# A change to a kernel

A Trainium2 kernel in raw Bass. Each change is traced through the code before it is run; then its result is given, and at the end why.

## The inputs

From the reference program:

~~~python
kernel_name = 'mk_adaln_ffn_d2_seqx_r8_31f2a5'
~~~

The reference program's inputs, by name, type and shape:

~~~text
x: float32 [4, 256, 256]
fside_BxSxS_0: float32 [4, 256, 256]
cond_512: float32 [4, 64]
L0_cond_w: float32 [256]
L0_cond_u: float32 [256]
L0_ffn_ln_w: float32 [256]
L0_ffn_ff_ln_w: float32 [256]
L0_ffn_wq: float32 [256, 2048]
L0_ffn_wk: float32 [256, 512]
L0_ffn_wv: float32 [256, 512]
L0_ffn_wo: float32 [2048, 256]
L0_ffn_gate_w: float32 [256, 8]
L0_ffn_w1: float32 [8, 256, 896]
L0_ffn_w3: float32 [8, 256, 896]
L0_ffn_w2: float32 [8, 896, 256]
L1_cond_w: float32 [256]
L1_cond_u: float32 [256]
L1_ffn_w_gate: float32 [704, 256]
L1_ffn_w_up: float32 [704, 256]
L1_ffn_w_down: float32 [256, 704]
L1_ffn_up_reorder_index: int32 [256]
L1_ffn_down_reorder_index: int32 [704]
~~~

## The kernel

This version passes the check below. Parts that the changes do not touch are left out, as marked.

~~~python
import numpy as np
import concourse.bass as bass
from concourse import mybir
from contextlib import ExitStack
F32 = mybir.dt.float32
F16 = mybir.dt.float16
I32 = mybir.dt.int32
U32 = mybir.dt.uint32
ALU = mybir.AluOpType
ACT = mybir.ActivationFunctionType
AX = mybir.AxisListType
P = 128
B, S, D = 4, 256, 256
TT = S // P
NT = B * TT
C = D // P
H, KVH, HD = 16, 4, 128
NE, FF = 8, 896
FC = FF // P
FA, FB = 4 * P, FF - 4 * P
MT = 2 * B * S // P + NE - 1
SLOTS = MT * P
WUP = C * FF * 2
WDOWN = FC * D
RING = 3
SLOTS_UP = 3
INTER = 704
# ... lines 28 to 33 stand in the diff
PAIR = 2 * S
KU = 2 * KVH
QU = 2 * H
LAG = 6
SCALE = float(HD) ** -0.5
BLK = 3 * P
# ... lines 40 to 42 left out
GROUPS = ((0, 1), (1, 1), (2, 2), (4, 2), (6, 2))
def constants():
# ... lines 45 to 48 left out
    rope = np.stack([np.concatenate([cos, cos]), np.concatenate([-sin, sin])], 1) / WS
    diag = np.where(np.arange(P)[None, :] > np.arange(P)[:, None], -1e38, 0.0)
    mask = np.concatenate([diag, np.zeros((P, P)), diag], 1)
    before = (np.arange(P)[:, None] < np.arange(P)[None, :]).astype(np.float32)
    iota = np.tile(np.arange(NE, dtype=np.float32), (P, 1))
    tiles = np.tile(np.arange(MT, dtype=np.float32), (P, 1))
    lane = np.tile(np.arange(P, dtype=np.float32), (P, 1))
    token = np.arange(NT)[None, :] * P + np.arange(P)[:, None]
    consts = np.concatenate([np.eye(P), mask, before, np.ones((P, P)), iota, tiles, lane, token, rope.reshape(P, -1)], 1)
    return np.ascontiguousarray(consts, dtype=np.float32)
def build(nc, t, out):
    ctx = ExitStack()
    with ctx:
        def sb(name, shape, dt=F32):
            return ctx.enter_context(nc.sbuf_tensor(name, shape, dt))
        def sem(name):
            return ctx.enter_context(nc.semaphore(name))
        def cut(region, offset, count, dt=F32):
            v = region[:, offset:offset + count]
            return v if dt == F32 else v.bitcast(dt)
        CN = P + BLK + P + P + NE + MT + P + NT + 2 * S
        con = sb("con", [P, CN])
        ident = con[:, 0:P]
        mask = con[:, P:P + BLK]
        before = con[:, P + BLK:2 * P + BLK]
# ... lines 74 to 76 left out
        iota_t = con[:, o + NE:o + NE + MT]
# ... lines 78 to 84 left out
        wreg = sb("wreg", [P, RING * (WUP + WDOWN) + 512])
        stage = cut(wreg, 0, stage_words).rearrange("p (c n) -> p c n", c=C)
        stage_wo = cut(wreg, 0, H * D).rearrange("p (h n) -> p h n", h=H)
        qkv16 = cut(wreg, stage_words, C * QKV, F16).rearrange("p (s c n) -> p s c n", s=2, c=C)
        wo16 = cut(wreg, 2 * stage_words, H * D, F16).rearrange("p (s h n) -> p s h n", s=2, h=H)
        up_w = [cut(wreg, RING * WDOWN + k * WUP, WUP).rearrange("p (m c n) -> p m c n", m=2, c=C) for k in range(SLOTS_UP)]
        breg = sb("breg", [P, 3 * 2 * PAIR + 2 * 4 * BLK])
        t1, t2, qr = (cut(breg, k * 2 * PAIR, 2 * PAIR).rearrange("p (k n) -> p k n", k=2) for k in range(3))
        pr = cut(breg, 6 * PAIR, 4 * BLK).rearrange("p (k b n) -> p k b n", k=2, b=2)
        pT = cut(breg, 6 * PAIR + 4 * BLK, 4 * BLK, F16).rearrange("p (k s b n) -> p k s b n", k=2, s=2, b=2)
        areg = sb("areg", [P, 4096 + 4096 + 2048 + 8192])
        kT = cut(areg, 0, 4096).rearrange("p (h n) -> p h n", h=KVH)
        v16 = cut(areg, 4096, 4096, F16).rearrange("p (s i n) -> p s i n", s=2, i=NT)
        hT = cut(areg, 8192, 2048, F16).rearrange("p (s c n) -> p s c n", s=2, c=C)
        oT = cut(areg, 10240, 1024, F16).rearrange("p (k s n) -> p k s n", k=2, s=2)
        f_tok = cut(areg, 0, 2048).rearrange("p (b i n) -> p b i n", b=B, i=TT)
        xn = cut(areg, 2048, 512)
        sg = cut(areg, 2560, 2048).rearrange("p (b n) -> p b n", b=B)
        def two_rows(offset, sets=1):
            v = cut(areg, offset, sets * 1024)
            return v.rearrange("p (q k n) -> p q k n", q=sets, k=2) if sets > 1 else v.rearrange("p (k n) -> p k n", k=2)
        def recurrence_buffers(base):
            return (two_rows(base, 2), two_rows(base + 2048, 2), two_rows(base + 4096), two_rows(base + 5120),
                    cut(areg, base + 6144, 512))
        cond_buf = (recurrence_buffers(10240), recurrence_buffers(6912))
        x_in = sb("x_in", [P, B, TT * D])
        xs = [cut(areg, at, D) for at in (0, D, 13568, 13568 + D)]
        xsT = cut(areg, 512, 2 * D).rearrange("p (k n) -> p k n", k=2)
        inner = cut(areg, 1024, FF)
        hhT = [cut(areg, at, FF, F16).rearrange("p (s c n) -> p s c n", s=2, c=FC) for at in (1920, 2816)]
        w2s = [[cut(region, at, FC * D // 2, F16).rearrange("p (c n) -> p c n", c=FC) for region, at in parts]
               for parts in (((areg, 4224), (areg, 5120)), ((areg, 6016), (breg, 5120)))]
# ... lines 117 to 123 stand in the diff
        qtT = [cut(areg, at, NI * P // 2, F16).rearrange("p (c n) -> p c n", c=NI) for at in (5216, 6240)]
        yo = cut(areg, 5728, 2 * D).rearrange("p (k n) -> p k n", k=2)
        xsig, xmix = (cut(breg, k * NT * D, NT * D).rearrange("p (i n) -> p i n", i=NT) for k in range(2))
        xval, xraised, xgrid = (cut(breg, 2 * NT * D + k * 2 * D, 2 * D).rearrange("p (i n) -> p i n", i=2) for k in range(3))
        gate0, gate1, tval0, tval1, tsc0, tsc1, tra0, tra1, tgrid = (cut(areg, 8832 + k * INTER, INTER) for k in range(9))
        tscaled, traised = (tsc0, tsc1), (tra0, tra1)
        gates, tvals = (gate0, gate1), (tval0, tval1)
        x0 = sb("x0", [P, NT, D])
        ratio1 = sb("ratio1", [P, NT, D])
        fT = ratio1[:, :, :].rearrange("p (b i) n -> p b (i n)", b=B)
        x1 = x0
        wln = sb("wln", [P, C])
        ffln = sb("ffln", [P, D])
        wu = sb("wu", [P, 4, C])
        cond = sb("cond", [P, B, 64])
        tf = sb("tf", [P, 6, B])
        dec = sb("dec", [P, 2, 2, C])
        decay = sb("decay", [P, 2, C, B])
        gate_w = sb("gate_w", [P, C, NE])
        mx = sb("mx", [P, 2, 4])
        sums = sb("sums", [P, 2, 2, 4])
        nhalf = sb("nhalf", [P, 4])
        ssq = sb("ssq", [P, 3, NT])
        srow = cut(areg, 14240, 2 * INTER + D)
        q1w = cut(areg, 15904, C * INTER, F16).rearrange("p (m c n) -> p m c n", m=2, c=C)
# ... lines 149 to 154 stand in the diff
        fold = [cut(breg, m * 2048, C * INTER).rearrange("p (c n) -> p c n", c=C) for m in range(2)]
        w_up = sb("w_up", [P, C * INTER])
        w_fold = [cut(region, 0, C * INTER, F16).rearrange("p (s c n) -> p s c n", s=2, c=C)
                  for region in (x_in.rearrange("p b n -> p (b n)"), w_up)]
        wmax = sb("wmax", [P, NI])
        winv = sb("winv", [P, NI])
        wscale = sb("wscale", [P, 3, NI])
        didx = sb("didx", [IQ, NI], I32)
# ... lines 163 to 165 left out
        pt2 = ctx.enter_context(nc.psum_tensor("pt2", [P, 2, 512], F32))
        po = ctx.enter_context(nc.psum_tensor("po", [P, 512], F32))
        pw = ctx.enter_context(nc.psum_tensor("pw", [P, 512], F32))
        rt = sb("rt", [P, 14, NT * NE])
        prefix = sb("prefix", [P, 4, NT * NE // 2 + (NT + 1) * NE])
# ... lines 171 to 176 left out
        gts = rt[:, 12, :].rearrange("p (k n) -> p k n", n=NT)
        ex8 = rt[:, 13, :].rearrange("p (k n) -> p k n", n=NE)
        exi = sb("exi", [P, 2, NE], I32)
        slotf = sb("slotf", [P, 2, NT])
        sloti = sb("sloti", [P, 2, NT], I32)
        cmp = sb("cmp", [P, MT * NE])
        tmap = sb("tmap", [P, 1, MT])
        tmi = sb("tmi", [1, MT], I32)
        endi = sb("endi", [1, NE], I32)
        identb = sb("identb", [P, P], F16)
        zeros = sb("zeros", [P, P], F16)
        rs = sb("rs", [P, 10, NT])
# ... lines 189 to 194 stand in the diff
        names = (
            "ident_in con_in par_in norm_in qkv_in wo_in didx_in rows_in h2_out scale_out scale_in "
            "act_link dve_link pool_link dve_paused "
            "fT_done fT_copied kmin_ready ek_ready e_ready tfsum tf_exp dec_exp sg_exp ku_ready uexp_ready u_ready u_used "
            "ratT_ready rat_done x0_ready ssq_ready rstd_ready xn_ready hTp_done hi_done hlo_done "
            "qkvhi_done qkvlo_done wohi_done wolo_done proj_done rope_done swap_done sin_done radd_done v_done vhi_done vlo_done "
# ... lines 201 to 211 stand in the diff
        s_x = [sem(f"x_in{b}") for b in range(B)]
        s_w = [sem(f"w_in{k}") for k in range(RING)]
        s_u = [sem(f"up_in{k}") for k in range(SLOTS_UP)]
        s_xs = [sem(f"xs_in{k}") for k in range(4)]
        s_y = [sem(f"y_out{k}") for k in range(2)]
        s_g = [sem(f"gather_in{k}") for k in range(len(GROUPS))]
# ... lines 218 to 221 left out
        def load_up(eng, n):
# ... lines 223 to 226 left out
            for m, name in enumerate(("L0_ffn_w1", "L0_ffn_w3")):
                eng.dma_start(up_w[k][:, m], t[name][bass.ds(e, 1)].rearrange("e (c p) n -> p (e c) n", p=P)).then_inc(s_u[k], 16)
# ... lines 229 to 232 left out
        def shifted_keys(engine, U, l, b):
            for c in range(C):
                last = engine.tensor_scalar(U[:, 1, c * S:(c + 1) * S], fT[:, b, c * S:(c + 1) * S], wu[:, 2 * l + 1, c:c + 1], 30.0,
                                            ALU.add, ALU.min)
            last.then_inc(s["ku_ready"], 1)
        @block.sync
        def _(sp):
            sp.dma_start(ident, t["consts"][:, 0:P]).then_inc(s["ident_in"], 16)
            sp.dma_start(cond[:, :, :], t["cond_512"].rearrange("(a b) n -> a b n", a=1).to_broadcast([P, B, 64]))\
# ... lines 242 to 250 left out
            sp.dma_start(ffln[:, :], t["L0_ffn_ff_ln_w"].rearrange("(a n) -> a n", a=1).to_broadcast([P, D]))\
# ... lines 252 to 309 left out
        def _(pe):
# ... lines 311 to 387 left out
            def prob_transposes(u, buf):
# ... lines 389 to 391 left out
                for b in range(2):
                    for k in range(3):
                        last = nc.tensor.transpose(pt2[:, b, k * P:(k + 1) * P], pr[:, buf, b, k * P:(k + 1) * P], ident)
# ... lines 395 to 439 left out
            def step(u, parity):
# ... lines 441 to 445 left out
                if u in (1, 2):
                    keep_clock(pw[:, :], 4)
# ... lines 448 to 464 left out
            nc.tensor.matmul(po[:, 128:128 + NT * NE], before, MK, start=True, stop=True)
            nc.tensor.matmul(po[:, 256:256 + NT * NE], ones, MK, start=True, stop=True).then_inc(s["rank_done"], 1)
            for k in range(2 * NT):
                if k % NT == 0:
# ... lines 469 to 474 stand in the diff
                for c in range(C):
                    last = nc.tensor.transpose(bank[:, D + c * P:D + (c + 1) * P],
                                               cond_buf[1][4][:, c * S + i * P:c * S + (i + 1) * P], ident)
                if i == TT - 1:
                    last.then_inc(s["rat_done"], 1)
                return last
            def weight_piece(m, kc, half, bank):
                pe.wait_ge(s["rq_ready"], m + 1)
                for j in range(NI // 2):
                    c = half * (NI // 2) + j
                    last = nc.tensor.transpose(bank[:, D:].bitcast(F16)[:, j * IQ:(j + 1) * IQ],
# ... lines 486 to 488 left out
            def down_piece(hc, half, bank):
                pe.wait_ge(s["rq_ready"], 3)
                for j in range(NI // 2):
                    c = half * (NI // 2) + j
                    last = nc.tensor.transpose(bank[0:IQ, D:].bitcast(F16)[:, j * P:(j + 1) * P],
# ... lines 494 to 503 left out
            def up(n, parity, part):
                first, count = (0, FA // P) if part == 0 else (FA // P, FB // P)
# ... lines 506 to 508 left out
                for m in range(2):
                    bank = up_pair(n, part)[:, m, :]
                    for j in range(count):
                        at = (first + j) * P
# ... lines 513 to 516 left out
            def down(n, parity, piece=None):
                pe.wait_ge(s["inner_low"], 2 * n + 2)
                pe.wait_ge(s["w2lo_done"], n + 1)
                if not isinstance(n, int) or n >= 1:
                    pe.wait_ge(s["y_copied"], n)
                if piece:
                    piece(pw)
                for c in range(FC):
                    last = split_products(pw[:, 0:D], lambda a: hhT[parity][:, a, c, :], lambda a: w2s[parity][a][:, c, :], c == 0, c == FC - 1)
                last.then_inc(s["down_done"], 1)
            pe.wait_ge(s["tmap_ready"], 1)
            pe.wait_ge(s["identb_ready"], 1)
            pe.sem_inc(s["down_done"], 1)
            x_transposes(0, 0)
            x_slot, y_slot = side_pieces(ratio_piece, weight_piece, down_piece)
            for n in range(MT + 1):
                parity = n % 2
# ... lines 534 to 539 stand in the diff
                elif n < MT:
                    pe.wait_ge(s["xT_copied"], MT)
                    ratio_piece(B - 1, 0, po).then_inc(s["xT_done"], 1)
                if n < MT:
                    up(n, parity, 1)
                if n >= 1:
                    down(n - 1, 1 - parity, y_slot.get(n))
            def quantised_transposes(i):
                group = [g for g, (first, count) in enumerate(GROUPS) if first <= i < first + count][0]
                pe.wait_ge(s["qx_ready"], group + 1)
                if i >= 1:
                    pe.wait_ge(s["qxT_copied"], i)
                else:
                    pe.wait_ge(s["xT_copied"], MT)
                for c in range(C):
                    last = nc.tensor.transpose(po[:, :].bitcast(F16)[:, c * P:(c + 1) * P], qx[:, i // 2 % 2, i % 2, c * P:(c + 1) * P], identb[:, :])
                last.then_inc(s["qxT_done"], 1)
            def first_products(i, m):
# ... lines 558 to 563 left out
                last.then_inc(s["gatep_done" if m == 0 else "upp_done"], 1)
            def gate_products(i):
                pe.wait_ge(s["qxT_copied"], i + 1)
                if i >= 1:
                    pe.wait_ge(s["gate_ready"], i)
# ... lines 569 to 571 left out
            def up_products(i):
                if i >= 1:
                    pe.wait_ge(s["inner_ready"], i)
                first_products(i, 1)
            def inner_transposes(i):
# ... lines 577 to 581 left out
                for c in range(NI):
                    last = nc.tensor.transpose(pt2[0:IQ, 0, :].bitcast(F16)[:, c * P:(c + 1) * P], qt[:, c * IQ:(c + 1) * IQ], identb[:, :])
                last.then_inc(s["qtT_done"], 1)
            def down_quantised(i):
# ... lines 586 to 588 left out
                else:
                    pe.wait_ge(s["y_copied"], MT)
                for c in range(NI):
                    last = nc.tensor.matmul(pw[:, 0:D], qtT[i % 2][0:IQ, c, :], q1d[0:IQ, c, :], start=c == 0, stop=c == NI - 1)
                last.then_inc(s["dn_done"], 1)
            pe.wait_ge(s["rq_copied"], 3)
# ... lines 595 to 601 stand in the diff
            quantised_transposes(1)
            up_products(0)
            gate_products(1)
            up_products(1)
            keep_clock(pt2[:, 1, :], 10)
            inner_transposes(0)
            keep_clock(pt2[:, 1, :], 16)
# ... lines 609 to 612 left out
            for i in range(3, NT):
# ... lines 614 to 619 left out
                keep_clock(pt2[:, 1, :], 2)
            inner_transposes(NT - 2)
            down_quantised(NT - 3)
            keep_clock(pt2[:, 1, :], 3)
            down_quantised(NT - 2)
            inner_transposes(NT - 1)
            keep_clock(pt2[:, 1, :], 4)
            down_quantised(NT - 1)
        @block.scalar
        def _(act):
            links = [0]
            def link(ins):
                links[0] += 1
                ins.then_inc(s["act_link"], 1)
                act.wait_ge(s["act_link"], links[0])
# ... lines 635 to 639 left out
            def exponential_of_keys(n, parity, bufs):
                E = bufs[0][:, parity]
                first = bufs is cond_buf[0]
                act.wait_ge(s["kmin_ready" if first else "ku_ready"], n + 1)
# ... lines 644 to 655 left out
            nc.scalar.activation(tf[:, 1, :], tf[:, 0, :], ACT.Exp, scale=-1.0).then_inc(s["tf_exp"], 1)
            link(nc.scalar.activation(dec[:, 0, :, :], wu[:, 0:4:2, :], ACT.Exp))
            nc.scalar.activation(dec[:, 1, :, :], dec[:, 0, :, :], ACT.Exp, scale=-1.0).then_inc(s["dec_exp"], 1)
# ... lines 659 to 665 left out
            def split_high():
                act.wait_ge(s["qkv_in"], 48)
                for c in range(C):
                    for q in range(2):
                        nc.scalar.activation(qkv16[:, 0, c, 0:20 * HD].rearrange("p (h q i) -> p h q i", q=2, i=HD // 2)[:, :, q, :],
                                             stage[:, c, q:20 * HD:2].rearrange("p (h i) -> p h i", i=HD // 2), ACT.Copy, scale=WS)
                nc.scalar.activation(qkv16[:, 0, :, 20 * HD:], stage[:, :, 20 * HD:], ACT.Copy, scale=WS).then_inc(s["qkvhi_done"], 1)
# ... lines 673 to 678 left out
            def normalise_rows(b):
# ... lines 680 to 682 left out
                for i in range(TT):
                    k = b * TT + i
                    last = nc.scalar.activation(xn[:, i * D:(i + 1) * D], x0[:, k, :], ACT.Copy, scale=ssq[:, 2, k:k + 1])
# ... lines 686 to 720 left out
            def pT_high(u, parity):
# ... lines 722 to 724 left out
                nc.scalar.copy(pT[:, parity, 0], pt2[:, :, 0:BLK]).then_inc(s["pThi_done"], 1)
# ... lines 726 to 730 left out
            for n in range(KU):
                swap_halves(n, pb[n % 2], n % 2)
                act.wait_ge(s["v_done"], n + 1)
                nc.scalar.copy(v16[:, 0, n, :], (po, pw)[n % 2][:, :]).then_inc(s["vhi_done"], 1)
            def wo_high(u):
                hs = slice(u * 4, u * 4 + 4)
                act.wait_ge(s["wo_in"], 16)
                nc.scalar.activation(wo16[:, 0, hs], stage_wo[:, hs], ACT.Copy, scale=WS).then_inc(s["wohi_done"], 1)
# ... lines 739 to 770 left out
            nc.scalar.activation(gts[:, :, 1], gts[:, :, 0], ACT.Exp).then_inc(s["ge_ready"], 1)
            def ratio_piece(b, i, bank):
                last = nc.scalar.copy(ratio1[:, bass.ds(b * TT + i, 1), :], bank[:, D:].rearrange("p (a n) -> p a n", a=1))
                if i == TT - 1:
                    last.then_inc(s["ratio1_copied"], 1)
            def weight_piece(m, kc, half, bank):
                w = INTER // 2
                last = nc.scalar.copy(q1w[:, bass.ds(m, 1), kc, half * w:(half + 1) * w],
                                      bank[:, D:D + w // 2].bitcast(F16).rearrange("p (a n) -> p a n", a=1))
                if (kc, half) == (1, 1):
                    last.then_inc(s["rq_copied"], 1)
            def down_piece(hc, half, bank):
                last = nc.scalar.copy(q1d[0:IQ, half * (NI // 2):(half + 1) * (NI // 2), hc * P:(hc + 1) * P],
                                      bank[0:IQ, D:].bitcast(F16).rearrange("p (c n) -> p c n", c=NI // 2))
# ... lines 785 to 796 left out
            def w2_high(n, parity):
                e = act.value_load(tmi[0:1, bass.ds(n, 1)], min_val=0, max_val=NE - 1)
# ... lines 799 to 801 left out
                nc.scalar.activation(w2s[parity][0].rearrange("p c n -> p (c n)"),
                                     wreg[:, bass.ds((e % RING) * WDOWN, WDOWN)], ACT.Copy, scale=WS).then_inc(s["w2hi_done"], 1)
            def inner_high(n, parity, part):
                lo, hi = (0, FA) if part == 0 else (FA, FF)
                act.wait_ge(s["inner_a_done" if part == 0 else "inner_b_done"], n + 1)
                if n >= 2:
                    act.wait_ge(s["down_done"], n)
                nc.scalar.copy(hhT[parity][:, 0, lo // P:hi // P, :], inner[:, lo:hi].rearrange("p (c n) -> p c n", n=P))\
# ... lines 810 to 815 stand in the diff
                nc.scalar.activation(w_fold[m][:, 0], fold[m], ACT.Copy, scale=WS).then_inc(s["fold_high"], 1)
            exponentials_at = {1: 0, 6: 1, 9: 2, 15: 3}
            for n in range(MT + 1):
                parity = n % 2
# ... lines 820 to 840 left out
                        load_up(act, n + SLOTS_UP)
                    inner_high(n, parity, 1)
                if n >= 1:
                    act.wait_ge(s["down_done"], n + 1)
# ... lines 845 to 858 stand in the diff
                if i >= 2:
                    act.wait_ge(s["upp_done"], i - 1)
                nc.scalar.copy(qxT[:, i % 2], po[:, 0:P].bitcast(F16).rearrange("p (c n) -> p c n", c=C)).then_inc(s["qxT_copied"], 1)
            def scaled_input(g):
                act.wait_ge(s["xinv_ready"], g + 1)
                if g >= 1:
                    act.wait_ge(s["qx_ready"], g)
                first, count = GROUPS[g]
                for k in range(count):
                    i = first + k
                    nc.scalar.activation(xval[:, k, :], xmix[:, i, :], ACT.Copy, scale=rs[:, 4, i:i + 1])
                    last = nc.scalar.activation(xraised[:, k, :], xmix[:, i, :], ACT.Copy, scale=rs[:, 5, i:i + 1])
                last.then_inc(s["xscaled_ready"], 1)
            def gate_of_tile(i):
                act.wait_ge(s["gatep_done"], i + 1)
                group = [g for g, (first, count) in enumerate(GROUPS) if first <= i < first + count][0]
                act.wait_ge(s["xout_ready"], group + 1)
                if i >= 2:
                    act.wait_ge(s["inner_ready"], i - 1)
                nc.scalar.activation(gates[i % 2].rearrange("p (k n) -> p k n", k=2), sc2[:, :, 0:IH], ACT.Silu,
                                     scale=rs[:, 3, i:i + 1]).then_inc(s["gate_ready"], 1)
            def scaled_inner(i):
# ... lines 881 to 883 left out
                nc.scalar.activation(tscaled[i % 2], tvals[i % 2], ACT.Copy, scale=rs[:, 8, i:i + 1])
                nc.scalar.activation(traised[i % 2], tvals[i % 2], ACT.Copy, scale=rs[:, 9, i:i + 1]).then_inc(s["scaled_ready"], 1)
            def copy_qtT(i):
# ... lines 887 to 889 left out
                nc.scalar.copy(qtT[i % 2][0:IQ, :, :], pt2[0:IQ, 0, :].bitcast(F16).rearrange("p (c n) -> p c n", c=NI)).then_inc(s["qtT_copied"], 1)
# ... lines 891 to 924 left out
        def _(dve):
            links = [0]
            V = nc.vector
            def link(ins):
                links[0] += 1
                ins.then_inc(s["dve_link"], 1)
                dve.wait_ge(s["dve_link"], links[0])
# ... lines 932 to 939 left out
            V.tensor_reduce(out=tf[:, 0, :], in_=cond[:, :, :], axis=AX.X, op=ALU.add).then_inc(s["tfsum"], 1)
            dve.wait_ge(s["tf_exp"], 1)
            link(V.tensor_scalar(tf[:, 2, :], tf[:, 1, :], 1.0, None, ALU.add))
# ... lines 943 to 967 left out
            def mixing_ratio(b):
# ... lines 969 to 973 left out
                V.tensor_tensor(fwd[:, :, :], fwd[:, :, :], U2[:, b % 2], ALU.add).then_inc(s["u_used"], 1)
# ... lines 975 to 1014 left out
            V.scalar_tensor_tensor(qkv16[:, 1, :, (H + KVH) * HD:], stage[:, :, (H + KVH) * HD:], WS, qkv16[:, 0, :, (H + KVH) * HD:],
                                   ALU.mult, ALU.subtract).then_inc(s["qkvlo_done"], 1)
# ... lines 1017 to 1026 left out
            def times_sin(n):
                dve.wait_ge(s["swap_done"], n + 1)
                V.tensor_tensor(batches_of(t2[:, n % 2, :]), batches_of(t2[:, n % 2, :]),
                                rope_sin.rearrange("p (a n) -> p a n", a=1).to_broadcast([P, 2, S]), ALU.mult).then_inc(s["sin_done"], 1)
            def v_low(i):
                dve.wait_ge(s["vhi_done"], i + 1)
                V.tensor_tensor(v16[:, 1, i, :], (po, pw)[i % 2][:, :], v16[:, 0, i, :], ALU.subtract).then_inc(s["vlo_done"], 1)
# ... lines 1034 to 1053 left out
            def row_max(u, parity):
# ... lines 1055 to 1058 left out
                for b in range(2):
                    for qb in range(2):
                        o, w = (0, P) if qb == 0 else (P, 2 * P)
                        k = 2 * b + qb
                        last = V.tensor_tensor_reduce(out=pr[:, parity, b, o:o + w], in0=sc2[:, b, o:o + w], in1=mask[:, o:o + w],
                                                      scale=-SCALE, scalar=3e38, op0=ALU.add, op1=ALU.min,
                                                      accum_out=mx[:, parity, k:k + 1])
                last.then_inc(s["max_done"], 1)
            def pT_low(u, parity):
                dve.wait_ge(s["pThi_done"], u + 1)
                V.tensor_tensor(pT[:, parity, 1], pt2[:, :, 0:BLK], pT[:, parity, 0], ALU.subtract).then_inc(s["pTlo_done"], 1)
            def o_low(u):
                dve.wait_ge(s["ohi_done"], u + 1)
                V.tensor_tensor(oT[:, u % 2, 1, :], po[:, :], oT[:, u % 2, 0, :], ALU.subtract).then_inc(s["olo_done"], 1)
            def residual(pair, k):
                dve.wait_ge(s["wo_done"], pair + 1)
                rows = x0[:, 4 * pair + 2 * k:4 * pair + 2 * k + 2, :].rearrange("p i n -> p (i n)")
                V.scalar_tensor_tensor(rows, wo_banks[k][:, :], 1.0 / (WS * WS), rows, ALU.mult, ALU.add).then_inc(s["x1a_done"], 1)
            def wo_low(u):
                hs = slice(u * 4, u * 4 + 4)
                dve.wait_ge(s["wohi_done"], u + 1)
                V.scalar_tensor_tensor(wo16[:, 1, hs], stage_wo[:, hs], WS, wo16[:, 0, hs], ALU.mult, ALU.subtract).then_inc(s["wolo_done"], 1)
# ... lines 1081 to 1119 left out
            iota = iota_e.rearrange("p (a e) -> p a e", a=1).to_broadcast([P, NT, NE])
            link(V.tensor_copy(idfv, i8.rearrange("p (i e) -> p i e", e=NE)[:, :, 0:2]))
            V.tensor_tensor(te(M1), iota, idfv[:, :, 0:1].to_broadcast([P, NT, NE]), ALU.is_equal)
            V.tensor_tensor(te(M2), iota, idfv[:, :, 1:2].to_broadcast([P, NT, NE]), ALU.is_equal)
            link(V.tensor_tensor(gts[:, :, 0], m8v[:, :, 1], m8v[:, :, 0], ALU.subtract))
            V.tensor_tensor(MK, M1, M2, ALU.add).then_inc(s["mk_ready"], 1)
            dve.sem_inc(s["d_ready"], 1)
            dve.wait_ge(s["ge_ready"], 1)
            link(V.tensor_scalar(gts[:, :, 2], gts[:, :, 1], 1.0, None, ALU.add))
            link(V.reciprocal(gts[:, :, 3], gts[:, :, 2]))
            link(V.tensor_tensor(gts[:, :, 4], gts[:, :, 3], gts[:, :, 1], ALU.mult))
# ... lines 1131 to 1135 left out
            for k in range(3):
                src = prefix[:, k]
                link(V.tensor_tensor(before_by(prefix[:, k + 1], 0), before_by(src, 0), before_by(src, NE << k), ALU.add))
            V.tensor_tensor(pos, po[:, 128:128 + NT * NE], car[:, 0:NT * NE], ALU.add)
            link(V.tensor_scalar(exi[:, 0, :], car[:, NT * NE:], float(P - 1), None, ALU.add))
            link(V.tensor_scalar(exi[:, 1, :], exi[:, 0, :], 7, None, ALU.logical_shift_right))
            link(V.tensor_copy(ex8[:, 1, :], exi[:, 1, :]))
            link(V.tensor_tensor_scan(out=ex8[:, 2, :], data0=ones[:, 0:NE], data1=ex8[:, 1, :], initial=0.0, op0=ALU.mult, op1=ALU.add))
            link(V.tensor_tensor(ex8[:, 3, :], ex8[:, 2, :], ex8[:, 1, :], ALU.subtract))
            link(V.tensor_scalar(ex8[:, 4, :], ex8[:, 3, :], float(P), None, ALU.mult))
            link(V.tensor_tensor(te(pos), te(pos), ex8[:, 4:5, :].to_broadcast([P, NT, NE]), ALU.add))
            V.tensor_tensor(prod, pos, M1, ALU.mult)
            link(V.tensor_tensor(prod2, pos, M2, ALU.mult))
            V.tensor_reduce(out=slotf[:, 0, :], in_=te(prod), axis=AX.X, op=ALU.add)
            link(V.tensor_reduce(out=slotf[:, 1, :], in_=te(prod2), axis=AX.X, op=ALU.add))
            V.tensor_copy(sloti[:, :, :], slotf[:, :, :]).then_inc(s["dve_link"], 1)
            links[0] += 1
            cmpv = cmp[:, :].rearrange("p (t e) -> p t e", e=NE)
            V.tensor_tensor(cmpv, ex8[:, 2:3, :].to_broadcast([P, MT, NE]),
                            iota_t.rearrange("p (t a) -> p t a", a=1).to_broadcast([P, MT, NE]), ALU.is_le).then_inc(s["cmp_ready"], 1)
            dve.wait_ge(s["dve_link"], links[0])
            slots = sloti[:, :, :].rearrange("p k i -> p (k i)")
            V.tensor_scalar(place[:, 0, :], slots, 7, None, ALU.logical_shift_right)
            link(V.tensor_scalar(place[:, 1, :], slots, P - 1, None, ALU.bitwise_and))
            V.tensor_copy(placef[:, :, :], place[:, :, :]).then_inc(s["dve_link"], 1)
            links[0] += 1
            dve.wait_ge(s["cmp_ready"], 1)
            V.tensor_reduce(out=tmap[:, 0, :], in_=cmpv, axis=AX.X, op=ALU.add).then_inc(s["cmp_ready"], 1)
            dve.wait_ge(s["dve_link"], links[0])
            def over(x, n):
                return x.rearrange("p (k a) -> p k a", a=1).to_broadcast([P, x.shape[1], n])
            link(V.tensor_tensor(hot_tile, iota_t.rearrange("p (a n) -> p a n", a=1).to_broadcast([P, 2 * NT, MT]),
                                 over(placef[:, 0, :], MT), ALU.is_equal))
            dve.wait_ge(s["cmp_ready"], 2)
            V.tensor_scalar(tmi[0:1, :], tmap[0:1, 0, :], float(NE - 1), None, ALU.min).then_inc(s["tmi_ready"], 1)
            for k in range(2):
                V.tensor_tensor(hot_tile[:, k * NT:(k + 1) * NT], hot_tile[:, k * NT:(k + 1) * NT], over(token_id, MT), ALU.mult)
            V.tensor_scalar(endi[0:1, :], ex8[0:1, 2, :], 1.0, None, ALU.add)
            for k in range(2):
                V.tensor_tensor(hot_place[:, k * NT:(k + 1) * NT], iota_p.rearrange("p (a n) -> p a n", a=1).to_broadcast([P, NT, P]),
                                over(placef[:, 1, k * NT:(k + 1) * NT], P), ALU.is_equal).then_inc(s["hot_ready"], 1)
            dve.wait_ge(s["ids_done"], 1)
            V.tensor_copy(row_ids[:, :], pw[:, 0:MT]).then_inc(s["ids_ready"], 1)
# ... lines 1179 to 1184 stand in the diff
                link(V.tensor_tensor(v, v, g, ALU.add))
                return V.tensor_tensor(dst, v, g, ALU.subtract)
            def recurrence_pieces(b):
                E2, U2, fwd, bwd, rat = cond_buf[1]
                n, parity = B + b, b % 2
                def channel_scans(c):
                    a = decay[:, 1, c, b:b + 1].to_broadcast([P, S])
                    for k in range(2):
                        src = E2[:, parity, k, c * S:(c + 1) * S]
                        V.tensor_tensor_scan(out=fwd[:, k, c * S:(c + 1) * S], data0=a, data1=src, initial=0.0,
                                             op0=ALU.mult, op1=ALU.add)
                        last = V.tensor_tensor_scan(out=bwd[:, k, c * S:(c + 1) * S][:, ::-1], data0=a, data1=src[:, ::-1],
                                                    initial=0.0, op0=ALU.mult, op1=ALU.add)
# ... lines 1198 to 1205 left out
                def add():
                    link(add_later_states(1, b, fwd, bwd))
                    V.tensor_tensor(fwd[:, :, :], fwd[:, :, :], U2[:, parity], ALU.add).then_inc(s["u_used"], 1)
# ... lines 1209 to 1217 left out
                return [first_scans, second_scans, add, lambda: invert(0), divide]
            def weight_pieces(m):
# ... lines 1220 to 1224 left out
                def scale():
                    dve.wait_ge(s["rows_in"], 32 * NI + 16 if down else (m + 1) * (16 * NI))
                    link(V.tensor_reduce(out=wm, in_=r3, axis=AX.X, op=ALU.max, apply_absolute_value=True))
# ... lines 1228 to 1230 left out
                def divide():
                    link(V.tensor_tensor(r3, r3, wi.rearrange("p (k a) -> p k a", a=1).to_broadcast([q, k, n]), ALU.mult))
# ... lines 1233 to 1235 left out
                def round_up():
                    link(V.tensor_tensor(r, r, g, ALU.add))
                def round_down():
                    if m >= 1:
                        dve.wait_ge(s["rqT_done"], m)
                    V.tensor_tensor(rq[0:q, 0:k * n], r, g, ALU.subtract).then_inc(s["rq_ready"], 1)
                return [scale, divide, grids, round_up, round_down]
# ... lines 1243 to 1248 left out
            def w2_low(n, parity):
                e = dve.value_load(tmi[0:1, bass.ds(n, 1)], min_val=0, max_val=NE - 1)
                dve.wait_ge(s["w2hi_done"], n + 1)
                V.scalar_tensor_tensor(w2s[parity][1].rearrange("p c n -> p (c n)"),
                                       wreg[:, bass.ds((e % RING) * WDOWN, WDOWN)], WS,
                                       w2s[parity][0].rearrange("p c n -> p (c n)"), ALU.mult, ALU.subtract).then_inc(s["w2lo_done"], 1)
            def inner_low(n, parity, part):
                lo, hi = (0, FA) if part == 0 else (FA, FF)
                dve.wait_ge(s["inner_high"], 2 * n + part + 1)
                V.tensor_tensor(hhT[parity][:, 1, lo // P:hi // P, :], inner[:, lo:hi].rearrange("p (c n) -> p c n", n=P),
                                hhT[parity][:, 0, lo // P:hi // P, :], ALU.subtract).then_inc(s["inner_low"], 1)
# ... lines 1260 to 1265 left out
            def fold_low(m):
                dve.wait_ge(s["fold_high"], m + 1)
                V.scalar_tensor_tensor(w_fold[m][:, 1], fold[m], WS, w_fold[m][:, 0], ALU.mult, ALU.subtract).then_inc(s["fold_low"], 1)
            for n in range(MT):
# ... lines 1270 to 1273 left out
                inner_low(n, n % 2, 0)
                w2_low(n, n % 2)
                inner_low(n, n % 2, 1)
                if n in beside_b:
                    beside_b[n]()
# ... lines 1279 to 1295 stand in the diff
                link(V.tensor_scalar(out, peak, 1.0 / FP8_MAX, None, ALU.mult))
                link(V.reciprocal(inverse, out))
                V.tensor_scalar(raised, inverse, 2.0 ** 20, None, ALU.mult).then_inc(done, 1)
            def nearest_e4m3(dst, v, raised, g):
                link(V.tensor_scalar(g.bitcast(I32), raised.bitcast(I32), 0x7F800000, 0x00400000, ALU.bitwise_and, ALU.bitwise_or))
                link(V.scalar_tensor_tensor(v, g, FP8_LEAST * MAGIC, v, ALU.max, ALU.add))
                return V.scalar_tensor_tensor(dst, g, FP8_LEAST * MAGIC, v, ALU.max, ALU.subtract, reverse1=True)
            def mix_input(g):
                first, count = GROUPS[g]
                dve.wait_ge(s["sgx_ready"], g + 1)
                value = xmix[:, first:first + count, :]
                link(V.tensor_tensor(value, xsig[:, first:first + count, :], ratio1[:, first:first + count, :], ALU.mult))
                scale_of_rows((2, 0, 4, 5), value, first, count, s["xinv_ready"])
                V.tensor_scalar(rs[:, 3, first:first + count], rs[:, 0, first:first + count], 1.0 / WS, None, ALU.mult).then_inc(s["xout_ready"], 1)
            def round_input(g):
                first, count = GROUPS[g]
                dve.wait_ge(s["xscaled_ready"], g + 1)
                if first >= 4:
                    dve.wait_ge(s["qxT_done"], first + count - 4)
                nearest_e4m3(qx[:, first // 2 % 2, first % 2:first % 2 + count, :], xval[:, 0:count, :], xraised[:, 0:count, :],
                             xgrid[:, 0:count, :]).then_inc(s["qx_ready"], 1)
            def inner_rows(i):
                dve.wait_ge(s["gate_ready"], i + 1)
                dve.wait_ge(s["upp_done"], i + 1)
# ... lines 1320 to 1324 left out
                last.then_inc(s["inner_ready"], 1)
                dve.wait_ge(s["inner_ready"], i + 1)
# ... lines 1327 to 1332 left out
            def output_rows(i):
                k = i % 2
                dve.wait_ge(s["dn_done"], i + 1)
                if i >= 2:
# ... lines 1337 to 1355 stand in the diff
            inner_rows(2)
            mix_input(4)
            round_input(3)
            inner_rows(3)
# ... lines 1360 to 1370 left out
        def _(pool):
            G = nc.gpsimd
            links = [0]
            def link(ins):
                links[0] += 1
                ins.then_inc(s["pool_link"], 1)
                pool.wait_ge(s["pool_link"], links[0])
            G.memset(zeros[:, :], 0.0).then_inc(s["zeros_ready"], 1)
            G.memset(prefix[:, :, :], 0.0).then_inc(s["zeros_ready"], 1)
            link(G.memset(nhalf[:, :], -0.5))
            def rstd(first, count, done):
                link(G.tensor_scalar(ssq[:, 1, first:first + count], ssq[:, 0, first:first + count], 1.0 / D, EPS, ALU.mult, ALU.add))
                G.tensor_tensor(ssq[:, 2, first:first + count], ssq[:, 1, first:first + count], nhalf[:, 0:count], ALU.pow).then_inc(done, 1)
            def recurrence_inputs(l, b):
# ... lines 1385 to 1390 left out
                if l == 0:
                    pool.wait_ge(s["ek_ready"], b + 1)
                    G.tensor_tensor(E[:, 0, :], E[:, 1, :], fT[:, b, :], ALU.mult).then_inc(s["e_ready"], 1)
                else:
                    G.tensor_scalar(E[:, 1, :], fT[:, b, :], 30.0, None, ALU.min)
                if n >= 1:
                    if n == 1:
                        pool.wait_ge(s["ku_ready"], 1)
                    shifted_keys(G, U, l, b)
                pool.wait_ge(s["uexp_ready"], n + 1)
                if l == 1:
                    G.tensor_tensor(E[:, 0, :], E[:, 1, :], fT[:, b, :], ALU.mult)
                G.tensor_tensor(U[:, 0, :], U[:, 1, :], fT[:, b, :], ALU.mult).then_inc(s["u_ready"], 1)
# ... lines 1404 to 1409 left out
            def rotated(n, parity, dst):
                pool.wait_ge(s["sin_done"], n + 1)
                G.tensor_tensor(dst, t1[:, parity, :], t2[:, parity, :], ALU.add).then_inc(s["radd_done"], 1)
            def rope_sum(n, parity):
                pool.wait_ge(s["swap_done"], n + 1)
                G.tensor_tensor(t2[:, parity, :].rearrange("p (b n) -> p b n", b=2), t2[:, parity, :].rearrange("p (b n) -> p b n", b=2),
                                rope_sin.rearrange("p (a n) -> p a n", a=1).to_broadcast([P, 2, S]), ALU.mult).then_inc(s["sin_done"], 1)
# ... lines 1417 to 1433 left out
            def gather_rows(name):
                for c in range(NI):
                    G.indirect_dma_start(out=rows[0:IQ, c * D:(c + 1) * D], out_offset=None, in_=t[name],
                                         in_offset=bass.IndirectOffsetOnAxis(ap=didx[:, c:c + 1], axis=0)).then_inc(s["rows_in"], 16)
# ... lines 1438 to 1441 left out
            pool.wait_ge(s["ids_ready"], 1)
            def gather_tiles(*tiles):
                for n in tiles:
                    if n >= 4:
                        pool.wait_ge(s["xT_done"], n - 3)
                    G.indirect_dma_start(out=xs[n % 4], out_offset=None, in_=h2_dram[:, :],
                                         in_offset=bass.IndirectOffsetOnAxis(ap=row_ids[:, n:n + 1], axis=0)).then_inc(s_xs[n % 4], 16)
            def send_scales(m):
                q, k, at = (IQ, NI, m * INTER) if m < 2 else (P, C, 2 * INTER)
                pool.wait_ge(s["wscale_ready"], m + 1)
                with nc.allow_non_contiguous_dma(reason="a scale of each partition"):
                    G.dma_start(scale_dram[at:at + q * k].rearrange("(k p) -> p k", p=q), wscale[0:q, m, 0:k]).then_inc(s["scale_out"], 16)
# ... lines 1454 to 1465 left out
            G.dma_start(rows[:, 0:C * INTER].rearrange("p (c n) -> p c n", c=C),
# ... lines 1467 to 1470 left out
            def add_residual(b):
                return G.tensor_tensor(x0[:, TT * b:TT * (b + 1), :].rearrange("p i n -> p (i n)"),
                                       x0[:, TT * b:TT * (b + 1), :].rearrange("p i n -> p (i n)"), x_in[:, b, :], ALU.add)
            def load_scales(lo, hi):
                G.dma_start(srow[:, lo:hi], scale_dram[lo:hi].rearrange("(a n) -> a n", a=1).to_broadcast([P, hi - lo]))\
                    .then_inc(s["scale_in"], 16)
            def fold_scales(m):
                G.tensor_tensor(fold[m], q1w[:, m], srow[:, m * INTER:(m + 1) * INTER].rearrange("p (a n) -> p a n", a=1)
                                .to_broadcast([P, C, INTER]), ALU.mult).then_inc(s["fold_ready"], 1)
# ... lines 1480 to 1490 left out
            add_residual(3).then_inc(s["xsum_ready"], 1)
# ... lines 1492 to 1494 left out
            gather_tiles(22)
            send_scales(2)
            pool.wait_ge(s["scale_out"], 48)
            load_scales(2 * INTER, 2 * INTER + D)
# ... lines 1499 to 1515 stand in the diff
          "L0_ffn_wv", "L0_ffn_wo", "L0_ffn_gate_w", "L0_ffn_w1", "L0_ffn_w3", "L0_ffn_w2", "L1_cond_w", "L1_cond_u",
          "L1_ffn_w_gate", "L1_ffn_w_up", "L1_ffn_w_down", "L1_ffn_down_reorder_index"]
def kernel(**inputs):
    import concourse.bacc as bacc
# ... lines 1520 to 1530 left out
~~~

## The check

Each version is built for the chip and then run in the instruction-level simulator with its race detector on. The run must end, and the outputs must be finite and agree with the reference within bounds. A version can fail by a data race, a semaphore race, a deadlock, NaN or inf, wrong values, a read of memory that it has not written, or a refusal by the build. The simulator fills memory that was never written with NaN and refuses most reads of bytes that still belong to an earlier tile.

## Change 1, to the kernel above

~~~diff
--- before.py
+++ after.py
@@ -28,6 +28,7 @@
 IQ = 88
 NI = INTER // IQ
 IH = INTER // 2
+GATE_LOW = 2048.0
 WS = 64.0
 EPS = 1e-5
 QKV = (H + 2 * KVH) * HD
@@ -117,7 +118,6 @@
         ysb = cut(areg, 3712, 2 * D).rearrange("p (k n) -> p k n", k=2)
         h2 = cut(areg, 14336, NT * D).rearrange("p (i n) -> p i n", i=NT)
         h2T = cut(areg, 16384, 2 * D).rearrange("p (k n) -> p k n", k=2)
-        y12 = cut(areg, 0, 2 * NT * D).rearrange("p (k i n) -> p k i n", k=2, i=NT)
         qx = cut(areg, 4224, 2 * D, F16).rearrange("p (k i n) -> p k i n", k=2, i=2)
         qxT = cut(areg, 8576, D, F16).rearrange("p (k c n) -> p k c n", k=2, c=C)
         qt = cut(areg, 4864, INTER // 2, F16)
@@ -149,6 +149,9 @@
         q1d = cut(areg, 17312, NI * D // 2, F16).rearrange("p (c n) -> p c n", c=NI)
         hot_place = cut(breg, 2048, NT * P, F16).rearrange("p (k n) -> p k n", n=P)
         hot_tile = cut(breg, 4096, NT * MT, F16).rearrange("p (k n) -> p k n", n=MT)
+        hot_gate = cut(breg, 4288, 2 * NT * MT, F16).rearrange("p (k s n) -> p k s n", s=2, n=MT)
+        gate_high = cut(breg, 4672, NT, F16).rearrange("p (k i) -> p k i", k=2)
+        gate_low = cut(breg, 4688, 2 * NT).rearrange("p (k i) -> p k i", k=2)
         rows = cut(breg, 0, 2048)
         grid = cut(breg, 2048, 2048)
         rq = cut(breg, 4096, 1024, F16)
@@ -189,6 +192,7 @@
         place = sb("place", [P, 2, 2 * NT], I32)
         placef = sb("placef", [P, 2, 2 * NT])
         row_ids = sb("row_ids", [P, MT], I32)
+        slot_gate = sb("slot_gate", [P, MT])
         h2_dram = nc.dram_tensor("h2_dram", (NT * P, D), F32).ap()
         scale_dram = nc.dram_tensor("scale_dram", (2 * INTER + D,), F32).ap()
         ys_dram = nc.dram_tensor("ys_dram", (SLOTS, D), F32).ap()
@@ -201,11 +205,11 @@
             "score_done max_done exp_done recip_done norm_done pT_done pThi_done pTlo_done "
             "av_done ohi_done olo_done zeros_ready wo_step wo_done x1a_done "
             "ssq2_ready rstd2_ready h2_ready h2T_done h2T_copied gate_tile d_ready ge_ready mk_ready rank_done tmap_ready "
-            "cmp_ready hot_ready ids_done ids_ready identb_ready "
+            "gates_split slot_gates slot_gate_ready cmp_ready hot_ready ids_done ids_ready identb_ready "
             "rq_ready rqT_done rq_copied ratio1_copied wscale_ready xsum_ready "
             "w_ready xT_done xT_copied upa_done upb_done silu_a_done silu_b_done inner_a_done inner_b_done "
             "inner_high inner_low tmi_ready w2hi_done w2lo_done down_done y_copied "
-            "x1_ready sgx_ready qx_ready qxT_done qxT_copied gatep_done upp_done gate_ready inner_ready "
+            "sgx_ready qx_ready qxT_done qxT_copied gatep_done upp_done gate_ready inner_ready "
             "inv_ready scaled_ready fold_ready fold_high fold_low xinv_ready xout_ready xscaled_ready qt_ready qtT_done qtT_copied dn_done yo_read yo_ready").split()
         s = {n: sem(n) for n in names}
         s_f = [sem(f"f_in{b}") for b in range(B)]
@@ -469,6 +473,11 @@
                     pe.wait_ge(s["hot_ready"], k // NT + 1)
                 last = nc.tensor.matmul(pw[:, 0:MT], hot_place[:, k, :], hot_tile[:, k, :], start=k == 0, stop=k == 2 * NT - 1)
             last.then_inc(s["ids_done"], 1)
+            pe.wait_ge(s["gates_split"], 1)
+            for k in range(2 * NT):
+                last = nc.tensor.matmul(pt2[:, 0, 0:2 * MT], hot_place[:, k, :], hot_gate[:, k].rearrange("p s n -> p (s n)"),
+                                        start=k == 0, stop=k == 2 * NT - 1)
+            last.then_inc(s["slot_gates"], 1)
             keep_clock(pt2[:, 1, :], 12)
             def ratio_piece(b, i, bank):
                 pe.wait_ge(s["ratT_ready"], B + b + 1)
@@ -534,6 +543,8 @@
                 if n < MT:
                     pe.wait_ge(s_u[n % SLOTS_UP], 32 * (n // SLOTS_UP + 1))
                     pe.wait_ge(s["xT_copied"], n + 1)
+                    if n == 1:
+                        pe.wait_ge(s["slot_gate_ready"], 1)
                     up(n, parity, 0)
                 if n + 1 < MT:
                     x_transposes(n + 1, (n + 1) % 4, x_slot.get(n))
@@ -595,7 +606,7 @@
             pe.wait_ge(s["fold_high"], 2)
             pe.wait_ge(s["fold_low"], 2)
             pe.wait_ge(s["inner_low"], 2 * MT)
-            pe.wait_ge(s["x1_ready"], 1)
+            pe.wait_ge(s_g[0], 32)
             keep_clock(pt2[:, 1, :], 10)
             quantised_transposes(0)
             gate_products(0)
@@ -810,6 +821,7 @@
                     .then_inc(s["inner_high"], 1)
             for k in range(2):
                 act.sem_inc(s_y[k], 16)
+            act.wait_ge(s["slot_gate_ready"], 1)
             x_slot, y_slot = side_pieces(ratio_piece, weight_piece, down_piece)
             def fold_high(m):
                 act.wait_ge(s["fold_ready"], m + 1)
@@ -845,14 +857,15 @@
                     if n in y_slot:
                         y_slot[n](pw)
                     act.wait_ge(s_y[1 - parity], 16 * ((n + 1) // 2))
-                    nc.scalar.activation(ysb[:, 1 - parity, :], pw[:, 0:D], ACT.Copy, scale=1.0 / WS).then_inc(s["y_copied"], 1)
+                    nc.scalar.activation(ysb[:, 1 - parity, :], pw[:, 0:D], ACT.Copy, scale=slot_gate[:, n - 1:n])\
+                        .then_inc(s["y_copied"], 1)
                     act.wait_ge(s["y_copied"], n)
                     act.dma_start(ys_dram[(n - 1) * P:n * P, :], ysb[:, 1 - parity, :]).then_inc(s_y[1 - parity], 16)
                 if n in (20, 21):
                     fold_high(n - 20)
             def input_gate(g):
-                act.wait_ge(s["x1_ready"], g + 1)
                 first, count = GROUPS[g]
+                act.wait_ge(s_g[g], 32 * count)
                 nc.scalar.activation(xsig[:, first:first + count, :], x1[:, first:first + count, :], ACT.Sigmoid).then_inc(s["sgx_ready"], 1)
             def copy_qxT(i):
                 act.wait_ge(s["qxT_done"], i + 1)
@@ -1179,6 +1192,24 @@
             V.tensor_copy(identb[:, :], ident).then_inc(s["identb_ready"], 1)
             dve.wait_ge(s["identb_ready"], 1)
             dve.sem_inc(s["tmap_ready"], 1)
+            link(V.tensor_tensor(hot_tile, iota_t.rearrange("p (a n) -> p a n", a=1).to_broadcast([P, 2 * NT, MT]),
+                                 over(placef[:, 0, :], MT), ALU.is_equal))
+            for k in range(2):
+                last = V.tensor_copy(gate_high[:, k], gts[:, :, 3 + k])
+            link(last)
+            for k in range(2):
+                last = V.tensor_tensor(gate_low[:, k], gts[:, :, 3 + k], gate_high[:, k], ALU.subtract)
+            link(last)
+            link(V.tensor_scalar(gate_low, gate_low, GATE_LOW, None, ALU.mult))
+            for k in range(2):
+                tiles = hot_tile[:, k * NT:(k + 1) * NT]
+                V.tensor_tensor(hot_gate[:, k * NT:(k + 1) * NT, 0], tiles, over(gate_high[:, k], MT), ALU.mult)
+                last = V.tensor_tensor(hot_gate[:, k * NT:(k + 1) * NT, 1], tiles, over(gate_low[:, k], MT), ALU.mult)
+            last.then_inc(s["gates_split"], 1)
+            dve.wait_ge(s["slot_gates"], 1)
+            link(V.tensor_copy(slot_gate[:, :], pt2[:, 0, 0:MT]))
+            link(V.scalar_tensor_tensor(slot_gate[:, :], pt2[:, 0, MT:2 * MT], 1.0 / GATE_LOW, slot_gate[:, :], ALU.mult, ALU.add))
+            V.tensor_scalar(slot_gate[:, :], slot_gate[:, :], 1.0 / WS, None, ALU.mult).then_inc(s["slot_gate_ready"], 1)
             def round_e4m3(link, dst, v, g):
                 link(V.tensor_scalar(g.bitcast(I32), v.bitcast(I32), 0x7F800000, None, ALU.bitwise_and))
                 link(V.tensor_scalar(g, g, FP8_LEAST, MAGIC, ALU.max, ALU.mult))
@@ -1279,17 +1310,9 @@
                 if n >= MT - 2:
                     fold_low(n - MT + 2)
             dve.wait_ge(s["xsum_ready"], 1)
+            dve.wait_ge(s["fold_low"], 2)
             dve.wait_ge(s["ratio1_copied"], B)
             dve.wait_ge(s["scale_in"], 32)
-            def combine(g):
-                first, count = GROUPS[g]
-                dve.wait_ge(s_g[g], 32 * count)
-                for k in range(2):
-                    for i in range(first, first + count):
-                        last = V.scalar_tensor_tensor(x1[:, i, :], y12[:, k, i, :], gts[:, i, 3 + k:4 + k], x1[:, i, :], ALU.mult, ALU.add)
-                    if k == 0:
-                        link(last)
-                last.then_inc(s["x1_ready"], 1)
             def scale_of_rows(at, value, i, n, done):
                 peak, out, inverse, raised = (rs[:, k, i:i + n] for k in at)
                 link(V.tensor_reduce(out=peak, in_=value, axis=AX.X, op=ALU.max, apply_absolute_value=True))
@@ -1337,19 +1360,14 @@
                     dve.wait_ge(s_o[k], 16 * (i // 2))
                 V.scalar_tensor_tensor(yo[:, k, :], pw[:, 0:D], rs[:, 7, i:i + 1], srow[:, 2 * INTER:], ALU.mult, ALU.mult)\
                     .then_inc(s["yo_read"], 1)
-            combine(0)
             mix_input(0)
-            combine(1)
             round_input(0)
             mix_input(1)
             round_input(1)
-            combine(2)
             inner_rows(0)
             inner_rows(1)
             round_inner(0)
             mix_input(2)
-            combine(3)
-            combine(4)
             round_input(2)
             round_inner(1)
             mix_input(3)
@@ -1499,17 +1517,23 @@
             pool.wait_ge(s["u_used"], 2 * B)
             pool.wait_ge(s_y[0], 16 * ((MT + 1) // 2 + 1))
             pool.wait_ge(s_y[1], 16 * (MT // 2 + 1))
-            def gather_group(g):
+            pool.wait_ge(s["xsum_ready"], 1)
+            def add_expert_rows(g, k):
                 first, count = GROUPS[g]
+                if k == 1:
+                    pool.wait_ge(s_g[g], 16 * count)
                 for i in range(first, first + count):
-                    for k in range(2):
-                        G.indirect_dma_start(out=y12[:, k, i, :], out_offset=None, in_=ys_dram[:, :],
-                                             in_offset=bass.IndirectOffsetOnAxis(ap=sloti[:, k, i:i + 1], axis=0)).then_inc(s_g[g], 16)
+                    G.indirect_dma_start(out=x1[:, i, :], out_offset=None, in_=ys_dram[:, :],
+                                         in_offset=bass.IndirectOffsetOnAxis(ap=sloti[:, k, i:i + 1], axis=0),
+                                         compute_op=ALU.add).then_inc(s_g[g], 16)
             def add_input(i):
                 pool.wait_ge(s["yo_read"], i + 1)
                 G.tensor_tensor(yo[:, i % 2, :], yo[:, i % 2, :], x1[:, i, :], ALU.add).then_inc(s["yo_ready"], 1)
-            for g in range(len(GROUPS)):
-                gather_group(g)
+            for g in range(len(GROUPS) + 1):
+                if g < len(GROUPS):
+                    add_expert_rows(g, 0)
+                if g >= 1:
+                    add_expert_rows(g - 1, 1)
             for i in range(NT):
                 add_input(i)
 INPUTS = ["x", "fside_BxSxS_0", "cond_512", "L0_cond_w", "L0_cond_u", "L0_ffn_ln_w", "L0_ffn_ff_ln_w", "L0_ffn_wq", "L0_ffn_wk",
~~~

### Trace

1. The hunks in order.
   - `GATE_LOW` is a new constant.
   - `y12` (areg 0..4096) is removed.
   - `hot_gate`, `gate_high` and `gate_low` are added in breg, and `slot_gate` is a new SBUF tensor.
   - Semaphores `gates_split`, `slot_gates` and `slot_gate_ready` are added; `x1_ready` is removed.
   - PE: 16 more matmuls go into `pt2[:, 0, 0:46]`, with a wait at n == 1. The tail's `x1_ready` wait becomes `s_g[0]`, 32.
   - ACT: a `slot_gate_ready` wait before the loop, `scale=slot_gate[:, n - 1:n]`, and `input_gate` now waits on `s_g[g]`.
   - DVE: the gate tables are built and `slot_gate` is made. `combine` and its calls go, and a `fold_low` wait comes.
   - Pool: gathers accumulate into `x1`, with a wait between k = 0 and k = 1.

2. Shapes and bytes. MT = 16 + 7 = 23 and NT = 8.
   - `hot_tile` has 184 words, 4096..4280. `hot_gate` has 368 words = 736 halves = 16·2·23, at 4288..4656. `gate_high` is 4672..4680 and `gate_low` 4688..4704. breg has 3072 + 3072 = 6144 words, so all fit and are disjoint.
   - `hot_place` at 2048..3072 is not touched.
   - SBUF: the large tensors are wreg 66560, areg 73728, breg 24576, con 5788, x_in, x0 and ratio1 24576, w_up 5632, rt 3584 and prefix 1664, which is 206108 bytes. The printed small ones come to about 5068, giving 211176, and `slot_gate` adds 92. The limit is about 212992. Some allocation lines are left out, so the total cannot be closed exactly; 92 bytes is small against the 1.7 KiB that remains in the printed sum.

3. Do the new tables land on live bytes? Before them lay `pr` (3072..4608) and `pT` (4608..6144) of attention, whose PE reads precede the routing that DVE has already consumed. Afterwards `rq` (4096..5120) covers them, and `grid` (2048..4096) covers `hot_place`. Both are written by DVE in `weight_pieces`, later in its stream than `dve.wait_ge(s["slot_gates"], 1)`, which the last PE matmul raises. The Trainium skill states that matmuls complete in program order, so one increment covers all 16. That closes it. `rows` (0..2048) does not overlap.

4. Is `hot_tile` rewritten while PE still reads it? DVE passes `dve.wait_ge(s["ids_done"], 1)` before `row_ids`, and the rewrite is later. The rewrite is linked before use. `gate_high` is linked, `gate_low` is linked, then scaled and linked. The inputs `gts[:, :, 3]` and `[..., 4]` were linked when made. `last.then_inc(s["gates_split"], 1)` follows all four products on the in-order queue.

5. Are the values right? `hot_place[:, k, :]` is lhsT (token by place) and `hot_gate[:, k]` is rhs (token by 46), so the output is [place, 46]: 23 high sums, then 23 low sums. The low half of an fp16 split is at most about 2^-12 for a gate below 1, times 2048 about 0.5, so it fits fp16. `scalar_tensor_tensor` adds low/2048 and the next op divides by WS = 64. The index is [place, tile], the layout of `row_ids`. ACT takes column n - 1 for tile n - 1. An empty slot gets 0 and a finite row, so 0 is stored. First use n = 1, column 0; last n = 23, column 22, in range. Only one PSUM input is read per DVE instruction.

6. Does the `pt2` bank get reused too early? The new sums are in bank 0 of `pt2`; `keep_clock(pt2[:, 1, :], 12)` writes the other bank. DVE reads bank 0 until `slot_gate_ready`. PE waits for that at n = 1 before `up(1, parity, 0)`. Whether `up(0, ...)` uses `pt2` depends on `up_pair`, which is left out. `po` and `pw` are taken by transposes and down, and `pt2` is one of the wide pairs; the printed guard fits a rotation that reaches it at n = 1. This is the one place that unseen lines leave open.

7. Can the new waits form a cycle? PE raises `ids_done`, then waits for `gates_split`. DVE needs only `ids_done` to reach it, then waits for `slot_gates`, which PE raises next. ACT waits for `slot_gate_ready` before its loop, and nothing DVE does between needs ACT's loop. The PE wait at n = 1 has the same source. No cycle.

8. The accumulating gathers. The Trainium skill warns that an accumulating DMA beside another access of the same bytes loses writes, and that the earlier semaphore must be waited for.
   - Group 0 (count 1): k = 0 brings `s_g[0]` to 16. Pool issues group 1's k = 0, then waits 16 and issues k = 1, reaching 32.
   - Group 2 (count 2): two DMAs reach 32, the wait is 16·2 = 32, then two more reach 64. Nothing else raises that semaphore before the wait, so 32 means both landed.
   - Group 4: its k = 1 runs at g = 5, after the wait for 32.
   
   The rows of the two DMAs within one k differ. GpSimd is the queue that the skill assigns accumulation to, and x1 and ys_dram are both F32, so no cast occurs.

9. Do the base values of `x1` precede the adds? `add_residual(3).then_inc(s["xsum_ready"], 1)` is earlier on Pool, and Pool now waits for it before the first gather. `ys_dram` is complete by the two `s_y` waits: 16·13 on slot 0 and 16·12 on slot 1, each counting the initial 16 plus 12 and 11 stores. These match 23 tiles.

10. Who now orders readers that used `x1_ready`? ACT `input_gate(g)` waits for 32·count: 32 for group 0, 64 for group 4, both adds landed. Pool's `add_input(i)` reads x1 after `yo_read`, which descends from `sgx_ready` and so from that wait.

11. `xsig` (breg 0..2048) overlaps `fold[0]` (0..1408), which DVE reads in `fold_low(0)`. ACT formerly waited for DVE's `combine`, later than this. Is the order lost? `fold_low(0)` runs at n = 21, before `inner_low(22, ...)` on DVE, whose FIFO is strict per the skill. `down(22)` waits for `inner_low` 46, then the y copy, the store, `s_y`, the gather and `s_g` follow. Thus `xsig` is written after that read. `fold[1]` (2048..3456), read at n = 22, meets only `xmix`, written by DVE after the added `dve.wait_ge(s["fold_low"], 2)`. Exactly two increments exist.

12. Other tail buffers: `qx` (areg 4224) lies on `w2s[0][0]`, used by `down(22)`, but its write descends from `s_g`. PE's `keep_clock(pt2[:, 1, :], 10)` still follows `inner_low` 46 and both fold waits, so the up banks have been consumed. Removing `y12` frees areg 0..4096 without moving a reader.

13. Weighing. The riskiest new access is the second accumulation into `x1`, closed by `pool.wait_ge(s_g[g], 16 * count)`; the next is `xsig` over `fold[0]`, closed through `inner_low` 46. What remains is the unseen `up_pair` rotation and the unprinted space. No fault follows from the printed lines, so a pass is expected.

Verdict before the run: it passes the check (chance of passing: 83 in 100).

### Result

The version passed the check. It also gave the right result on a Trainium2 chip.

## Why change 1 passed

A near version failed with a data race:

~~~text
RaceCondition: Single-core race (core 0)
WRITE(breg) without proper synchronization with prior op READ(breg) which is DVE instruction #853, but this WRITE is only synchronized with DVE instructions through #852.
Prior Instruction I-7814 : DVE TensorScalarPtr wait:S[fold_high]>=2 out=[dt.float16@w_up_set+1408:[[2816, 128], [1, 1408]]] in=[dt.float32@breg_set+2048:[[6144, 128], [1, 1408]], 64, dt.float16@w_up_set:[[2816, 128], [1, 1408]]] op0=AluOpType.mult reverse0=False op1=AluOpType.subtract reverse1=False apply_transpose=False is_tensor_scalar_addr=False is_scalar_tensor_tensor=True is_tensor_tensor_scan=False negate_second_output=False  update:S[fold_low]++1
[cut]
~~~

From that version to this one:

~~~diff
--- before.py
+++ after.py
@@ -1311,4 +1311,5 @@
                     fold_low(n - MT + 2)
             dve.wait_ge(s["xsum_ready"], 1)
+            dve.wait_ge(s["fold_low"], 2)
             dve.wait_ge(s["ratio1_copied"], B)
             dve.wait_ge(s["scale_in"], 32)
~~~

The weak place is `xmix` over `fold[1]`. `fold[1]` occupies breg words 2048 to 3456, and `mix_input(0)` writes `xmix` words 2048 to 2304. The last reader is `fold_low(1)`, the final DVE instruction of the tile loop.

In the kernel before the change, `combine(0)` stood between them. Its `link(last)` made DVE wait for its own increment, made after `fold_low(1)`. The change removes `combine`. What remains is `dve.wait_ge(s["sgx_ready"], g + 1)`, whose chain runs back through ACT, the gathers, the `ys_dram` stores and `down(22)` to `inner_low(22, ...)`, one step before `fold_low(1)`.

`dve.wait_ge(s["fold_low"], 2)` closes the gap: exactly two increments exist, so DVE proceeds only after both reads.

The near version lacks only that line. Its message names DVE #853 as the reader of `breg_set+2048`, incrementing `fold_low`, with the later write synchronised only through #852. That fits the chain ending at `inner_low(22, 1)`. The message cuts off the writer; in the printed code only `xmix` is written over those words after the tile loop, first by `mix_input(0)`'s product on DVE. The deciding rule follows from the message together with that writer: the checker wants even a DVE write that follows a DVE read of the same bytes to be ordered by a completed wait or an explicit drain.

The trace in hindsight. The forecast was right. Step 11 decided it: `fold[1]` (2048..3456) meets `xmix`, "written by DVE after the added `dve.wait_ge(s["fold_low"], 2)`", and the near run fails at exactly that place. The step did not say that the removed `link(last)` in `combine` was the old protection.

The recounts hold: 211176 bytes plus 92, 46 increments of `inner_low`, 12 and 11 stores, and 16·count between the two adds.

Step 6 rested on the left-out `up_pair`, and step 2 on left-out allocations. The pass, with the right result on the chip, settles both doubts for this version, and it agrees with the accumulation order of step 8.

To carry over. When a block is removed from an engine's stream, check whether its link waits also ordered an earlier read on that engine before a later write to an aliased region. Trace the remaining semaphore chain to the exact last instruction it covers.
